# A change to a kernel

A Trainium2 kernel in raw Bass. Each change is traced through the code before it is run; then its result is given, and at the end why.

## The inputs

The reference program's inputs, by name, type and shape:

~~~text
x: float32 [32, 128, 128]
ctx_1024: float32 [32, 77, 128]
mask_1x1xSxS2_ik0: int32 [1, 1, 128, 77]
L0_xattn_W_q: float32 [128, 128]
L0_xattn_b_q: float32 [128]
L0_xattn_W_k: float32 [128, 128]
L0_xattn_b_k: float32 [128]
L0_xattn_W_v: float32 [128, 128]
L0_xattn_b_v: float32 [128]
L0_xattn_W_o: float32 [128, 128]
L0_xattn_b_o: float32 [128]
L0_ffn_Wp: float32 [128, 128]
L0_ffn_sim_matrix: float32 [8, 128]
L0_ffn_temperature: float32 []
L0_ffn_W1: float32 [8, 128, 512]
L0_ffn_b1: float32 [8, 512]
L0_ffn_W2: float32 [8, 512, 128]
L0_ffn_b2: float32 [8, 128]
~~~

## The kernel

This version passes the check below. Parts that the changes do not touch are left out, as marked.

~~~python
import concourse.bass as bass
from concourse import mybir
from contextlib import ExitStack
import math
def xattn_moe_kernel(nc, x, ctx, mask, w_q, b_q, w_k, b_k, w_v, b_v, w_o, b_o,
                     w_p, sim, temp, w1, b1, w2, b2, out):
    f32, bf16, i32, u32 = mybir.dt.float32, mybir.dt.bfloat16, mybir.dt.int32, mybir.dt.uint32
    ALU, ACT, AX = mybir.AluOpType, mybir.ActivationFunctionType, mybir.AxisListType
    NB, S, D = x.shape
    SK = ctx.shape[1]
    NE, _, F = w1.shape
    H = 16
    DH = D // H
    P = 128
    assert S == P and D == P
    NTOK = NB * S
    TOPK = 2
    G = 4
    HG = H // G
    QR = P // G
    HB = 512 // SK
    SCALE = 1.0 / math.sqrt(DH)
    MASKED = -3.0e38
    LN_EPS = 1e-5
    NORM_EPS2 = 1e-24
    FC = F // P
    REGION = NTOK + P
    N_TILES = (NTOK * TOPK + NE * (P - 1)) // P
    SPARE = N_TILES - NTOK * TOPK // P
    ROW = 132
    SKIP = 1 << 20
    RING = 4
    FRING = 8
    N_CONSTS = 15
    AHEAD = 3
    TT = N_TILES + AHEAD
    assert (NE - 1) * FC < 32
    lists = nc.dram_tensor("lists", (NE * REGION + SPARE * P, ROW), f32, kind="Internal").ap()
    results = nc.dram_tensor("results", (TOPK * NTOK, D), f32, kind="Internal").ap()
    est = ExitStack()
    with est:
        def sb(name, shape, dt=f32):
            return est.enter_context(nc.sbuf_tensor(name, shape, dt))
        def sem(name):
            return est.enter_context(nc.semaphore(name))
        identf = sb("identf", [P, P])
# ... lines 47 to 51 left out
        neghalf = sb("neghalf", [P, 1])
        iota_e = sb("iota_e", [P, NE + 1])
        list_base = sb("list_base", [P, NE + 1])
        iota_t = sb("iota_t", [P, TT])
        dests = sb("dests", [P, NB, TOPK], i32)
        fill = sb("fill", [P, ROW])
        wnat = sb("wnat", [P, 5, P])
# ... lines 59 to 106 left out
        mv2 = sb("mv2", [P, 2, 2])
        ve2 = sb("ve2", [P, 2])
        rstd2 = sb("rstd2", [P, 2])
        rows = sb("rows", [P, RING, TOPK, ROW])
# ... lines 111 to 126 left out
        slots = sb("slots", [P, RING, TOPK], i32)
        cnt = sb("cnt", [P, NE])
        cnti = sb("cnti", [P, NE], i32)
        ntil_i = sb("ntil_i", [P, NE], i32)
        ntil = sb("ntil", [P, NE])
        ones8 = sb("ones8", [P, NE])
        cum = sb("cum", [P, NE])
        start9 = sb("start9", [P, NE + 1])
        cmp = sb("cmp", [P, TT, NE + 1])
        texp = sb("texp", [P, TT])
        rbase = sb("rbase", [P, TT])
        tab_w = sb("tab_w", [P, TT], i32)
        bias_at = sb("bias_at", [P, TT])
        tab_b = sb("tab_b", [P, TT], i32)
        tab_r = sb("tab_r", [P, TT], i32)
        tmin = sb("tmin", [P, TT])
        fill_r = sb("fill_r", [P, NE], i32)
        expd = sb("expd", [P, NB])
        den = sb("den", [P, NB])
        p1 = sb("p1", [P, NB])
        p2 = sb("p2", [P, NB])
        xt = sb("xt", [P, FRING, ROW])
# ... lines 149 to 153 left out
        CH = 4
        YRING = 4
        ys = sb("ys", [P, YRING, TOPK, CH, D])
        warm = sb("warm", [P, 1])
        def on_pool(b):
            return b % 8 in (2, 5, 7)
        def summed_before(b, pool):
            return sum(on_pool(n) == pool for n in range(b))
        ps_s = est.enter_context(nc.psum_tensor("ps_s", [P, 3, 512], f32))
        ps_t = est.enter_context(nc.psum_tensor("ps_t", [P, 2, 512], f32))
        ps_a = est.enter_context(nc.psum_tensor("ps_a", [P, 512], f32))
        ps_b = est.enter_context(nc.psum_tensor("ps_b", [P, 512], f32))
        ps_o = est.enter_context(nc.psum_tensor("ps_o", [P, 512], f32))
        l_w, l_sim, l_bqk, l_mask, l_rows, l_w1, l_w2, l_b2 = (
            sem(n) for n in ("l_w", "l_sim", "l_bqk", "l_mask", "l_rows", "l_w1", "l_w2", "l_b2"))
        consts, filled, spare_filled = sem("consts"), sem("filled"), sem("spare_filled")
        wt_done, wt_copied, wpt_copied, simt_copied = (sem(n) for n in ("wt_done", "wt_copied", "wpt_copied", "simt_copied"))
        sim_sqd, sim_inv, sim_dir, simt_done, wgp_done, wgp_copied = (
            sem(n) for n in ("sim_sqd", "sim_inv", "sim_dir", "simt_done", "wgp_done", "wgp_copied"))
# ... lines 173 to 176 left out
        scattered = [sem(f"scattered{r}") for r in range(RING)]
# ... lines 178 to 181 left out
                 "n2_ready rn_ready ginv_ready gv_ready top_ready idx_ready diff_ready ohs_ready sel_ready selsum_ready "
                 "rank_done rk_ready prod_ready slot_ready").split()
        E = {n: sem(n) for n in names}
        cnt_done, ends_ready, tab_step, tab_ready, p_exp, p_step = (
            sem(n) for n in ("cnt_done", "ends_ready", "tab_step", "tab_ready", "p_exp", "p_step"))
        xt_loaded = [sem(f"xt_loaded{r}") for r in range(FRING)]
        returned = [sem(f"returned{r}") for r in range(FRING)]
        fnames = "xtT_done xtT_ready w1c_ready up_done h_ready act_ready down_done eo_ready".split()
        FE = {n: sem(n) for n in fnames}
        y_loaded = [sem(f"y_loaded{r}") for r in range(YRING)]
        sum1, sum2, weighted, pool_sum1, pool_sum2, stored = (
            sem(n) for n in ("sum1", "sum2", "weighted", "pool_sum1", "pool_sum2", "stored"))
        def known(b):
            return isinstance(b, int)
        def after(eng, s, b):
            assert known(b) or b.min_val >= 0
            if not known(b) or b >= 0:
                eng.wait_ge(s, b + 1)
        def settled(eng):
            eng.nop(nofuse=True)
        def after_dma(eng, ring, b, r, n=16):
            assert known(b) or b.min_val >= r
            if not known(b) or b >= 0:
                eng.wait_ge(ring[r], (b - r) * (n // len(ring)) + n)
        def steps(eng, step, first, last, lo, hi, body=RING):
            n = (hi - lo + 1) // body * body
            for i in range(first, lo):
                step(i, i)
            with eng.Fori(lo, lo + n - body + 1, body) as i0:
                for u in range(body):
                    step(i0 + u, lo + u)
            for i in range(lo + n, last + 1):
                step(i, i)
        def has(i, k, n=NB):
            return not known(i) or 0 <= i + k < n
        def at(ap, b):
            return ap[:, b, :] if known(b) else ap[:, bass.ds(b, 1), :].rearrange("p a n -> p (a n)")
        def fill_lists(eng, experts):
            eng.wait_ge(ends_ready, 1)
            for e in experts:
                row = eng.value_load(fill_r[0:1, e:e + 1], min_val=e * REGION, max_val=e * REGION + NTOK)
                eng.dma_start(lists[bass.ds(row, P), :], fill[:, :]).then_inc(spare_filled, 16)
        block = est.enter_context(nc.Block())
        @block.sync
        def _(sp):
            def step(i, m):
                b, r = i, m % RING
                if has(i, 0):
                    after(sp, E["xn_ready"], b - RING)
                    after(sp, E["xb_ready"], b - RING)
                    sp.dma_start(xin[:, r, :], x[b, :, :] if known(b) else x[bass.ds(b, 1), :, :].rearrange("a s d -> (a s) d")
                                 ).then_inc(x_loaded[r], 16)
                    after(sp, E["cT_done"], b - RING)
                    sp.dma_start(cin[0:SK, r, :], ctx[b, :, :] if known(b) else ctx[bass.ds(b, 1), :, :].rearrange("a s d -> (a s) d")
                                 ).then_inc(c_loaded[r], 16)
            step(0, 0)
            sp.dma_start(wnat[:, 1, :], w_k).then_inc(l_w, 16)
            sp.dma_start(wnat[:, 0, :], w_q).then_inc(l_w, 16)
            sp.dma_start(simn[:, :], sim).then_inc(l_sim, 16)
            sp.dma_start(b1n[:, :], b1.rearrange("e (c f) -> (e c) f", f=P)).then_inc(l_sim, 16)
            sp.dma_start(maski[:, :], mask.rearrange("a b q k -> (a b q) k")).then_inc(l_mask, 16)
            for b in range(1, RING):
                step(b, b)
            sp.dma_start(w1s[:, :].rearrange("p (e f) -> p e f", e=NE), w1.rearrange("e d f -> d e f")).then_inc(l_w1, 16)
            sp.dma_start(w2s[:, :].rearrange("p (e c d) -> p e c d", e=NE, c=FC),
                          w2.rearrange("e (c p) d -> p e c d", p=P)).then_inc(l_w2, 16)
            sp.dma_start(b2s[:, :], b2.rearrange("e d -> (e d)").partition_broadcast(P)).then_inc(l_b2, 16)
            steps(sp, step, RING, NB - 1, RING, NB - 1)
            sp.wait_ge(filled, 1)
            for n in range(SPARE):
                sp.dma_start(lists[NE * REGION + n * P:NE * REGION + (n + 1) * P, :], fill[:, :]).then_inc(spare_filled, 16)
            fill_lists(sp, range(0, NE // 2))
            sp.wait_ge(spare_filled, 16 * (SPARE + NE))
            for r in range(RING):
                sp.wait_ge(scattered[r], NB // RING * 16 * TOPK)
            sp.wait_ge(tab_ready, 1)
            def load_tile(j, m):
                r = m % FRING
                after(sp, FE["xtT_done"], j - FRING)
                after_dma(sp, returned, j - FRING, r)
                row = sp.value_load(tab_r[0:1, j:j + 1] if known(j) else tab_r[0:1, bass.ds(j, 1)],
                                    min_val=0, max_val=NE * REGION + (SPARE - 1) * P)
                sp.dma_start(xt[:, r, :], lists[bass.ds(row, P), :]).then_inc(xt_loaded[r], 16)
            steps(sp, load_tile, 0, N_TILES - 1, FRING, N_TILES - 1, FRING)
            for r in range(FRING):
                sp.wait_ge(returned[r], len(range(r, N_TILES, FRING)) * 16)
            res = results.rearrange("(k c t p) d -> c k p t d", k=TOPK, t=CH, p=P)
            def load_results(c):
                for k in range(TOPK):
                    sp.dma_start(ys[:, c % YRING, k, :, :], res[c, k]).then_inc(y_loaded[c % YRING], 16)
            for c in range(YRING):
                load_results(c)
            for c in range(NB // CH):
                sp.wait_ge(sum2, summed_before(CH * (c + 1), False))
                sp.wait_ge(pool_sum2, summed_before(CH * (c + 1), True))
                if c + YRING < NB // CH:
                    load_results(c + YRING)
                sp.dma_start(out[c * CH:(c + 1) * CH, :, :].rearrange("t p d -> p t d"), x2[:, c * CH:(c + 1) * CH, :]
                             ).then_inc(stored, 16)
            sp.wait_ge(stored, 16 * (NB // CH))
        @block.gpsimd
        def _(pool):
            nc.gpsimd.memset(identf[:, :], 0.0).then_inc(consts, 1)
            nc.gpsimd.memset(onesb[:, :], 1.0).then_inc(consts, 1)
            nc.gpsimd.memset(headmask[:, :], 1.0).then_inc(consts, 1)
            nc.gpsimd.memset(neghalf[:, :], -0.5).then_inc(consts, 1)
            nc.gpsimd.memset(fill[:, :], 0.0).then_inc(consts, 1)
            nc.gpsimd.memset(selsum[:, 0, :], 0.0).then_inc(consts, 1)
            pool.wait_ge(consts, 6)
            nc.gpsimd.affine_select(out=identf[:, :], in_=identf[:, :], compare_op=ALU.not_equal, fill=1.0, base=0,
                                    pattern=[[-1, P]], channel_multiplier=1).then_inc(consts, 1)
            nc.gpsimd.affine_select(out=tri[:, :], in_=onesb[:, :], compare_op=ALU.is_gt, fill=0.0, base=0,
                                    pattern=[[1, P]], channel_multiplier=-1).then_inc(consts, 1)
            nc.gpsimd.affine_select(out=headmask[:, :], in_=headmask[:, :], compare_op=ALU.is_ge, fill=0.0, base=0,
                                    pattern=[[-DH, H]], channel_multiplier=1).then_inc(consts, 1)
            pool.wait_ge(consts, 9)
            nc.gpsimd.affine_select(out=headmask[:, :], in_=headmask[:, :], compare_op=ALU.is_ge, fill=0.0, base=DH - 1,
                                    pattern=[[DH, H]], channel_multiplier=-1).then_inc(consts, 1)
            nc.gpsimd.tensor_copy(identb[:, :], identf[:, :]).then_inc(consts, 1)
            nc.gpsimd.iota(iota_e[:, :], [[1, NE + 1]], base=0, channel_multiplier=0,
                           allow_small_or_imprecise_dtypes=True).then_inc(consts, 1)
            nc.gpsimd.iota(list_base[:, :], [[REGION, NE + 1]], base=0, channel_multiplier=0,
                           allow_small_or_imprecise_dtypes=True).then_inc(consts, 1)
            nc.gpsimd.iota(iota_t[:, :], [[1, TT]], base=0, channel_multiplier=0,
                           allow_small_or_imprecise_dtypes=True).then_inc(consts, 1)
            nc.gpsimd.iota(dests[:, :, :], [[P, NB], [NTOK, TOPK]], base=0, channel_multiplier=1).then_inc(consts, 1)
            nc.gpsimd.iota(fill[:, D:D + 1].bitcast(i32), [[1, 1]], base=SKIP, channel_multiplier=0).then_inc(filled, 1)
            pool.wait_ge(consts, N_CONSTS)
            pool.dma_start(bv[:, :], b_v.partition_broadcast(P)).then_inc(l_rows, 16)
            pool.dma_start(bo_row[:, :], b_o.partition_broadcast(P)).then_inc(l_rows, 16)
            pool.dma_start(tempc[:, :], temp.partition_broadcast(P)).then_inc(l_rows, 16)
            pool.wait_ge(sim_sqd, 1)
            nc.gpsimd.tensor_scalar(sim_n2[:, 1:2], sim_n2[:, 0:1], NORM_EPS2, 1.0, ALU.max, ALU.mult).then_inc(sim_inv, 1)
            pool.wait_ge(sim_inv, 1)
            nc.gpsimd.tensor_tensor(sim_n2[:, 2:3], sim_n2[:, 1:2], neghalf[0:NE, :], ALU.pow).then_inc(sim_inv, 1)
            pool.wait_ge(vzero, 4)
            pool.wait_ge(headmask4_ready, 1)
            def step(i, m):
                if has(i, 2):
                    b, r = i + 2, (m + 2) % RING
                    after(pool, E["ln1"], b)
                    settled(pool)
                    nc.gpsimd.tensor_scalar(ve1[:, r:r + 1], mv1[:, r, 1:2], LN_EPS, 1.0, ALU.add, ALU.mult).then_inc(E["var1"], 1)
                    after(pool, E["var1"], b)
                    after(pool, E["xn_ready"], b - RING)
                    nc.gpsimd.tensor_tensor(rstd1[:, r:r + 1], ve1[:, r:r + 1], neghalf[:, :], ALU.pow).then_inc(E["rs1"], 1)
                if has(i, -4):
                    b, r = i - 4, (m - 4) % 2
                    after(pool, E["sq_ready"], b)
                    settled(pool)
                    nc.gpsimd.tensor_scalar(n2c[:, r:r + 1], n2[:, r:r + 1], NORM_EPS2, 1.0, ALU.max, ALU.mult
                                            ).then_inc(E["n2_ready"], 1)
                    after(pool, E["n2_ready"], b)
                    nc.gpsimd.tensor_tensor(rn[:, r:r + 1], n2c[:, r:r + 1], neghalf[:, :], ALU.pow).then_inc(E["rn_ready"], 1)
                    after(pool, E["rn_ready"], b)
                    after(pool, E["gv_ready"], b - 2)
                    nc.gpsimd.tensor_tensor(ginv[:, r:r + 1], rn[:, r:r + 1], invtemp[:, :], ALU.mult
                                            ).then_inc(E["ginv_ready"], 1)
                if has(i, -5):
                    b, r = i - 5, (m - 5) % RING
                    after(pool, E["dest_ready"], b)
                    after(pool, E["xn2_ready"], b)
                    after(pool, E["slot_ready"], b)
                    settled(pool)
                    for k in range(TOPK):
                        nc.gpsimd.indirect_dma_start(lists, bass.IndirectOffsetOnAxis(ap=slots[:, r, k:k + 1], axis=0),
                                                     rows[:, r, k, :], None).then_inc(scattered[r], 16)
                if has(i, -2):
                    b, r = i - 2, (m - 2) % 2
                    after(pool, E["ln2"], b)
                    settled(pool)
                    nc.gpsimd.tensor_scalar(ve2[:, r:r + 1], mv2[:, r, 1:2], LN_EPS, 1.0, ALU.add, ALU.mult).then_inc(E["var2"], 1)
                    after(pool, E["var2"], b)
                    after(pool, E["xn2_ready"], b - 2)
                    nc.gpsimd.tensor_tensor(rstd2[:, r:r + 1], ve2[:, r:r + 1], neghalf[:, :], ALU.pow).then_inc(E["rs2"], 1)
                    r = (m - 2) % RING
                    after_dma(pool, scattered, b - RING, r, 16 * TOPK)
                    settled(pool)
                    d = dests[:, b, :] if known(b) else dests[:, bass.ds(b, 1), :].rearrange("p a n -> p (a n)")
                    nc.gpsimd.tensor_copy(rows[:, r, :, D:D + 1].rearrange("p k o -> p (k o)").bitcast(i32), d
                                          ).then_inc(E["dest_ready"], 1)
                if has(i, 1):
                    b, r = i + 1, (m + 1) % RING
                    after_dma(pool, x_loaded, b, r)
                    nc.gpsimd.tensor_tensor(at(x2, b), xin[:, r, :], bo[:, :], ALU.add).then_inc(E["xb_ready"], 1)
                if has(i, 2):
                    b, r = i + 2, (m + 2) % 2
                    after(pool, E["k_ready"], b)
                    after(pool, E["s1_done"], b - 2)
                    nc.gpsimd.tensor_tensor(kbd[:, r, :, :], kT[:, r, :].unsqueeze(1).to_broadcast([P, HG, SK]),
                                            headmask4[:, :].unsqueeze(2).to_broadcast([P, HG, SK]), ALU.mult
                                            ).then_inc(E["kbd_ready"], 1)
# ... lines 374 to 376 left out
            steps(pool, step, -1, NB + 4, 6, NB - 3)
            def give_back(j, m):
                r = m % FRING
                after(pool, FE["eo_ready"], j)
                settled(pool)
                nc.gpsimd.indirect_dma_start(results, bass.IndirectOffsetOnAxis(ap=xt[:, r, D:D + 1].bitcast(i32), axis=0),
                                             eo[:, r, :], None, bounds_check=TOPK * NTOK - 1, oob_is_err=False
                                             ).then_inc(returned[r], 16)
            steps(pool, give_back, 0, N_TILES - 1, 0, N_TILES - 1, FRING)
            for c in range(NB // CH):
                mine = [b for b in range(c * CH, (c + 1) * CH) if on_pool(b)]
                pool.wait_ge(weighted, TOPK * summed_before(CH * (c + 1), True))
                for b in mine:
                    nc.gpsimd.tensor_tensor(x2[:, b, :], ys[:, c % YRING, 0, b % CH, :], x2[:, b, :], ALU.add).then_inc(pool_sum1, 1)
                for b in mine:
                    pool.wait_ge(pool_sum1, summed_before(b + 1, True))
                    nc.gpsimd.tensor_tensor(x2[:, b, :], ys[:, c % YRING, 1, b % CH, :], x2[:, b, :], ALU.add).then_inc(pool_sum2, 1)
        @block.tensor
        def _(pe):
            pe.wait_ge(l_w, 16 * 5)
            pe.wait_ge(consts, N_CONSTS)
            for n in range(4):
                last = nc.tensor.transpose(ps_t[:, 0, n * P:(n + 1) * P], wnat[:, n, :], identf[:, :])
            last.then_inc(wt_done, 1)
            nc.tensor.transpose(ps_t[:, 1, 0:P], wnat[:, 4, :], identf[:, :])
            pe.wait_ge(l_sim, 16 * 2)
            nc.tensor.transpose(ps_t[:, 1, P:P + NE * FC], b1n[:, :], identf[0:NE * FC, 0:NE * FC]).then_inc(wt_done, 1)
            pe.wait_ge(wt_copied, 1)
            def scores(r, bank, first=True, last=True):
                h0, nh = bank * HB, min(HB, H - bank * HB)
                groups = range(h0 // HG, (h0 + nh - 1) // HG + 1)
# ... lines 408 to 520 left out
            pe.wait_ge(sim_dir, 1)
            nc.tensor.transpose(ps_o[:, 0:NE], simd[:, :], identf[0:NE, 0:NE]).then_inc(simt_done, 1)
            step(-1, -1)
            pe.wait_ge(simt_copied, 1)
            nc.tensor.matmul(ps_o[:, 0:NE], wnat[:, 4, :], simT[:, :], start=True, stop=True).then_inc(wgp_done, 1)
            pe.wait_ge(mask_ready, 1)
            step(0, 0)
# ... lines 528 to 530 left out
            after(pe, E["selsum_ready"], NB - 1)
            after(pe, E["rk_ready"], NB - 1)
            nc.tensor.matmul(ps_b[:, 0:NE], onesb[:, :], selsum[:, NB % 2, :], start=True, stop=True).then_inc(cnt_done, 1)
            pe.wait_ge(l_w2, 16)
            pe.wait_ge(tab_ready, 1)
            ps_x = [ps_a, ps_b]
            ps_e = [ps_o, ps_s[:, 2, :]]
            def tile(j, m):
                if has(j, 2, N_TILES):
                    r, q = m % 2, (m + 2) % FRING
                    after_dma(pe, xt_loaded, j + 2, q)
                    after(pe, FE["xtT_ready"], j)
                    nc.tensor.transpose(ps_x[r][:, 0:P], xt[:, q, 0:D], identf[:, :]).then_inc(FE["xtT_done"], 1)
                if has(j, 1, N_TILES):
                    r = (m + 1) % 2
                    after(pe, FE["xtT_ready"], j + 1)
                    after(pe, FE["w1c_ready"], j + 1)
                    after(pe, FE["h_ready"], j - 1)
                    for c in range(FC):
                        last = nc.tensor.matmul(ps_s[:, r, c * P:(c + 1) * P], w1c[:, r, c * P:(c + 1) * P], xtT[:, r, :],
                                                start=True, stop=True)
                    last.then_inc(FE["up_done"], 1)
                if has(j, -1, N_TILES):
                    r = (m - 1) % 2
                    b = j - 1
                    e = pe.value_load(tab_w[0:1, b:b + 1] if known(b) else tab_w[0:1, bass.ds(b, 1)],
                                      min_val=0, max_val=(NE - 1) * F)
                    after(pe, FE["act_ready"], j - 1)
                    after(pe, FE["eo_ready"], j - 3)
                    for c in range(FC):
                        last = nc.tensor.matmul(ps_e[r][:, 0:D], hT[:, r, c * P:(c + 1) * P], w2s[:, bass.ds(e + c * D, D)],
                                                start=(c == 0), stop=(c == FC - 1))
                    last.then_inc(FE["down_done"], 1)
            steps(pe, tile, -2, N_TILES, 3, N_TILES - 3, FRING)
        @block.scalar
        def _(act):
# ... lines 567 to 581 left out
            def step(i, m):
                r0, r1 = m % 2, (m + 1) % 2
                if has(i, 0):
                    after(act, E["t3_done"], i - 2)
                    after(act, E["rec_ready"], i - 2)
                    after(act, E["max2"], i)
                    for hd in range(2 * HB, H):
                        c = (hd - 2 * HB) * SK
                        last = nc.scalar.activation(pr[:, r0, hd, :], ps_s[:, 2, c:c + SK], ACT.Exp, bias=mx[:, r0, hd:hd + 1],
                                                    accum_out=sums[:, r0, hd:hd + 1])
                    last.then_inc(E["exp2_done"], 1)
                if has(i, 1):
                    after(act, E["xT_done"], i + 1)
                    after(act, E["q_done"], i - 1)
                    nc.scalar.activation(xT[:, r1, :], ps_a[:, 0:P], ACT.Copy).then_inc(E["xT_ready"], 1)
                if has(i, 2):
                    after(act, E["cT_done"], i + 2)
                    after(act, E["v_done"], i)
                    after(act, E["k_done"], i)
                    nc.scalar.activation(cT[:, r0, :], ps_b[:, 0:SK], ACT.Copy).then_inc(E["cT_ready"], 1)
                if has(i, -1):
                    probs_out(i, 0)
                    probs_out(i, 1)
                if has(i, -3):
                    after(act, E["xn2T_done"], i - 3)
                    after(act, E["g_done"], i - 5)
                    nc.scalar.activation(xn2T[:, r1, :], ps_a[:, 0:P], ACT.Copy).then_inc(E["xn2T_ready"], 1)
                if has(i, 2):
                    after(act, E["k_done"], i + 2)
                    after(act, E["kbd_ready"], i)
                    nc.scalar.activation(kT[:, r0, :], ps_b[:, 0:SK], ACT.Identity, bias=bk[:, 0:1]).then_inc(E["k_ready"], 1)
                if has(i, -1):
                    after(act, E["recT_done"], i - 1)
                    after(act, E["cx_ready"], i - 3)
                    nc.scalar.activation(recT[:, r1, :], ps_o[:, P:2 * P], ACT.Copy).then_inc(E["recT_ready"], 1)
                    probs_out(i, 2)
                    probs_out(i, 3)
                if has(i, 1):
                    after(act, E["q_done"], i + 1)
                    after(act, E["s1_done"], i - 1)
                    for g in range(G):
                        rws = slice(g * QR, (g + 1) * QR)
                        last = nc.scalar.activation(qz[rws, r1, g, :], ps_a[rws, 0:P], ACT.Identity, bias=bqs[rws, 0:1], scale=SCALE)
                    last.then_inc(E["q_ready"], 1)
                if has(i, -3):
                    after(act, E["g_done"], i - 3)
                    after(act, E["ginv_ready"], i - 5)
                    after(act, E["sq_ready"], i - 4)
                    nc.scalar.activation(sq_junk[:, :], ps_b[:, 0:D], ACT.Square, accum_out=n2[:, r1:r1 + 1]
                                         ).then_inc(E["sq_ready"], 1)
                    after(act, E["gv_ready"], i - 5)
                    nc.scalar.activation(dots[:, r1, :], ps_b[:, D:D + NE], ACT.Copy).then_inc(E["dots_ready"], 1)
                if has(i, 0):
                    after(act, E["sub1"], i)
                    p = pr[:, r0, 0:2 * HB, :].rearrange("p h k -> p (h k)")
                    nc.scalar.activation(p, p, ACT.Exp).then_inc(E["exp_done"], 1)
# ... lines 638 to 641 left out
            nc.scalar.activation(wg[:, 0:D], ps_t[:, 1, 0:P], ACT.Copy).then_inc(wpt_copied, 1)
            nc.scalar.activation(b1T[:, 0:NE * FC], ps_t[:, 1, P:P + NE * FC], ACT.Copy).then_inc(wpt_copied, 1)
            act.wait_ge(simt_done, 1)
            nc.scalar.activation(simT[:, :], ps_o[:, 0:NE], ACT.Copy).then_inc(simt_copied, 1)
# ... lines 646 to 648 left out
            act.wait_ge(wgp_done, 1)
            nc.scalar.activation(wg[:, D:D + NE], ps_o[:, 0:NE], ACT.Copy).then_inc(wgp_copied, 1)
            steps(act, step, 0, NB + 2, 5, NB - 3)
            act.wait_ge(filled, 1)
            fill_lists(act, range(NE // 2, NE))
            act.wait_ge(E["diff_ready"], NB)
            nc.scalar.activation(expd[:, :], diff[:, :], ACT.Exp).then_inc(p_exp, 1)
            nc.scalar.activation(warm[:, :], neghalf[:, :], ACT.Gelu)
            act.wait_ge(l_w1, 16)
            act.wait_ge(tab_ready, 1)
            def tile(j, m):
                r = m % 2
                if has(j, 2, N_TILES):
                    b = j + 2
                    e = act.value_load(tab_w[0:1, b:b + 1] if known(b) else tab_w[0:1, bass.ds(b, 1)],
                                       min_val=0, max_val=(NE - 1) * F)
                    after(act, FE["up_done"], j)
                    settled(act)
                    nc.scalar.activation(w1c[:, r, :], w1s[:, bass.ds(e, F)], ACT.Copy).then_inc(FE["w1c_ready"], 1)
                if has(j, 0, N_TILES):
                    after(act, FE["h_ready"], j)
                    after(act, FE["down_done"], j - 2)
                    nc.scalar.activation(hT[:, r, :], h[:, r, :], ACT.Gelu).then_inc(FE["act_ready"], 1)
            steps(act, tile, -2, N_TILES - 1, 2, N_TILES - 3, FRING)
            act.wait_ge(p_step, 4)
            for c in range(NB // CH):
                act.wait_ge(y_loaded[c % YRING], (c // YRING + 1) * 16 * TOPK)
                for b in range(c * CH, (c + 1) * CH):
                    if on_pool(b):
# ... lines 678 to 681 left out
        def _(dve):
# ... lines 683 to 692 left out
            def bank(n, nh):
                return ps_s[:, n, 0:nh * SK].rearrange("p (h k) -> p h k", k=SK)
            hs = 2 * HB
            def maximum(i, r, n, hd, nh):
                after(dve, E[f"s{n}_done"], i)
                nc.vector.tensor_reduce(mx[:, r, hd:hd + nh], bank(n, nh), AX.X, ALU.max, negate=True).then_inc(E[f"max{n}"], 1)
# ... lines 699 to 727 left out
                        nc.vector.tensor_reduce(slots[:, r, :], prod[:, :, :], AX.X, ALU.add).then_inc(E["slot_ready"], 1)
# ... lines 729 to 820 left out
            nc.vector.tensor_scalar(negb[:, :, :], maski[:, :].unsqueeze(1).to_broadcast([P, HB, SK]), 0.0, MASKED,
                                    ALU.is_equal, ALU.mult).then_inc(mask_ready, 1)
            nc.vector.tensor_scalar(maskn[:, :], maski[:, :], 0.0, None, ALU.not_equal).then_inc(mask_step, 1)
            dve.wait_ge(mask_step, 1)
            nc.vector.tensor_reduce(anyk[:, 0:1], maskn[:, :], AX.X, ALU.max).then_inc(mask_step, 1)
            dve.wait_ge(mask_step, 2)
            nc.vector.reciprocal(anyk[:, 1:2], anyk[:, 0:1]).then_inc(mask_step, 1)
            dve.wait_ge(mask_step, 3)
            nc.vector.tensor_scalar(anyk[:, 2:3], anyk[:, 1:2], 0.0, None, ALU.mult).then_inc(mask_step, 1)
            dve.wait_ge(mask_step, 4)
            dve.wait_ge(l_rows, 16 * 3)
            nc.vector.reciprocal(invtemp[:, :], tempc[:, :]).then_inc(itemp, 1)
            nc.vector.tensor_scalar(bo[:, :], bo_row[:, :], anyk[:, 2:3], None, ALU.add).then_inc(bo_ready, 1)
            steps(dve, step, -1, NB + 4, 6, NB - 4)
            n_steps = [0]
            def link(ins):
                n_steps[0] += 1
                ins.then_inc(tab_step, 1)
                dve.wait_ge(tab_step, n_steps[0])
            dve.wait_ge(cnt_done, 1)
            link(nc.vector.tensor_copy(cnt[:, :], ps_b[:, 0:NE]))
            nc.vector.tensor_tensor(fill_r[:, :], cnt[:, :], list_base[:, 0:NE], ALU.add).then_inc(ends_ready, 1)
            link(nc.vector.tensor_scalar(cnti[:, :], cnt[:, :], float(P - 1), None, ALU.add))
            link(nc.vector.tensor_scalar(ntil_i[:, :], cnti[:, :], P.bit_length() - 1, None, ALU.arith_shift_right))
            link(nc.vector.tensor_copy(ntil[:, :], ntil_i[:, :]))
            link(nc.vector.tensor_tensor_scan(cum[:, :], ones8[:, :], ntil[:, :], 0.0, ALU.mult, ALU.add))
            link(nc.vector.tensor_tensor(cmp[:, :, 0:NE], iota_t[:, :].unsqueeze(2).to_broadcast([P, TT, NE]),
                                         cum[:, :].unsqueeze(1).to_broadcast([P, TT, NE]), ALU.is_ge))
            link(nc.vector.tensor_reduce(texp[:, :], cmp[:, :, 0:NE], AX.X, ALU.add))
            link(nc.vector.tensor_scalar(tmin[:, :], texp[:, :], float(NE - 1), float(F), ALU.min, ALU.mult))
            link(nc.vector.tensor_copy(tab_w[:, :], tmin[:, :]))
            link(nc.vector.tensor_scalar(bias_at[:, :], tmin[:, :], float(FC) / F, None, ALU.mult))
            link(nc.vector.tensor_copy(tab_b[:, 0:AHEAD], bias_at[:, 0:AHEAD]))
            link(nc.vector.scalar_tensor_tensor(tab_b[:, AHEAD:TT], bias_at[:, 0:TT - AHEAD], 32.0, bias_at[:, AHEAD:TT],
                                                ALU.mult, ALU.add))
            link(nc.vector.tensor_copy(start9[:, 0:1], list_base[:, 0:1]))
            link(nc.vector.scalar_tensor_tensor(start9[:, 1:NE + 1], cum[:, :], -float(P), list_base[:, 1:NE + 1],
                                                ALU.mult, ALU.add))
            link(nc.vector.tensor_tensor(cmp[:, :, :], texp[:, :].unsqueeze(2).to_broadcast([P, TT, NE + 1]),
                                         iota_e[:, :].unsqueeze(1).to_broadcast([P, TT, NE + 1]), ALU.is_equal))
            link(nc.vector.tensor_tensor(cmp[:, :, :], cmp[:, :, :], start9[:, :].unsqueeze(1).to_broadcast([P, TT, NE + 1]),
                                         ALU.mult))
            link(nc.vector.tensor_reduce(rbase[:, :], cmp[:, :, :], AX.X, ALU.add))
            nc.vector.scalar_tensor_tensor(tab_r[:, :], iota_t[:, :], float(P), rbase[:, :], ALU.mult, ALU.add).then_inc(tab_ready, 1)
            dve.wait_ge(E["diff_ready"], NB)
            nc.vector.memset(den[:, :], 1.0).then_inc(p_step, 1)
            dve.wait_ge(p_exp, 1)
            dve.wait_ge(p_step, 1)
            nc.vector.tensor_tensor(den[:, :], den[:, :], expd[:, :], ALU.add).then_inc(p_step, 1)
            dve.wait_ge(p_step, 2)
            nc.vector.reciprocal(p1[:, :], den[:, :]).then_inc(p_step, 1)
            dve.wait_ge(p_step, 3)
            nc.vector.tensor_tensor(p2[:, :], expd[:, :], p1[:, :], ALU.mult).then_inc(p_step, 1)
            dve.wait_ge(tab_ready, 1)
            dve.wait_ge(wpt_copied, 2)
            dve.wait_ge(l_b2, 16)
# ... lines 877 to 894 left out
                    nc.vector.tensor_copy(xtT[:, r, :], ps_x[r][:, 0:P]).then_inc(FE["xtT_ready"], 1)
# ... lines 896 to 915 left out
_INS = ['x', 'ctx_1024', 'mask_1x1xSxS2_ik0', 'L0_xattn_W_q', 'L0_xattn_b_q', 'L0_xattn_W_k', 'L0_xattn_b_k',
        'L0_xattn_W_v', 'L0_xattn_b_v', 'L0_xattn_W_o', 'L0_xattn_b_o', 'L0_ffn_Wp', 'L0_ffn_sim_matrix',
        'L0_ffn_temperature', 'L0_ffn_W1', 'L0_ffn_b1', 'L0_ffn_W2', 'L0_ffn_b2']
_OUTS = [((32, 128, 128), 'float32')]
def kernel(**inputs):
# ... lines 921 to 926 left out
    for name in _INS:
        a = _np.ascontiguousarray(inputs[name])
        arrays[f"in_{name}_dram"] = a
        args.append(nc.dram_tensor(f"in_{name}_dram", a.shape, _mybir.dt.from_np(a.dtype), kind="ExternalInput").ap())
    for i, (shape, dtype) in enumerate(_OUTS):
        dt = _mybir.dt.from_np(_np.dtype(dtype))
        args.append(nc.dram_tensor(f"out_{i}_dram", shape, dt, kind="ExternalOutput").ap())
# ... lines 934 to 938 left out
~~~

## The check

Each version is built for the chip and then run in the instruction-level simulator with its race detector on. The run must end, and the outputs must be finite and agree with the reference within bounds. A version can fail by a data race, a semaphore race, a deadlock, NaN or inf, wrong values, a read of memory that it has not written, or a refusal by the build. The simulator fills memory that was never written with NaN and refuses most reads of bytes that still belong to an earlier tile.

## Change 1, to the kernel above

~~~diff
--- before.py
+++ after.py
@@ -24,9 +24,8 @@
     LN_EPS = 1e-5
     NORM_EPS2 = 1e-24
     FC = F // P
-    REGION = NTOK + P
+    REGION = P + NTOK
     N_TILES = (NTOK * TOPK + NE * (P - 1)) // P
-    SPARE = N_TILES - NTOK * TOPK // P
     ROW = 132
     SKIP = 1 << 20
     RING = 4
@@ -35,7 +34,7 @@
     AHEAD = 3
     TT = N_TILES + AHEAD
     assert (NE - 1) * FC < 32
-    lists = nc.dram_tensor("lists", (NE * REGION + SPARE * P, ROW), f32, kind="Internal").ap()
+    lists = nc.dram_tensor("lists", (NE * REGION, ROW), f32, kind="Internal").ap()
     results = nc.dram_tensor("results", (TOPK * NTOK, D), f32, kind="Internal").ap()
     est = ExitStack()
     with est:
@@ -52,7 +51,7 @@
         neghalf = sb("neghalf", [P, 1])
         iota_e = sb("iota_e", [P, NE + 1])
         list_base = sb("list_base", [P, NE + 1])
-        iota_t = sb("iota_t", [P, TT])
+        iota_p = sb("iota_p", [P, 1])
         dests = sb("dests", [P, NB, TOPK], i32)
         fill = sb("fill", [P, ROW])
         wnat = sb("wnat", [P, 5, P])
@@ -131,16 +130,18 @@
         ntil = sb("ntil", [P, NE])
         ones8 = sb("ones8", [P, NE])
         cum = sb("cum", [P, NE])
-        start9 = sb("start9", [P, NE + 1])
-        cmp = sb("cmp", [P, TT, NE + 1])
-        texp = sb("texp", [P, TT])
-        rbase = sb("rbase", [P, TT])
-        tab_w = sb("tab_w", [P, TT], i32)
-        bias_at = sb("bias_at", [P, TT])
-        tab_b = sb("tab_b", [P, TT], i32)
-        tab_r = sb("tab_r", [P, TT], i32)
-        tmin = sb("tmin", [P, TT])
-        fill_r = sb("fill_r", [P, NE], i32)
+        starts = sb("starts", [P, 2, NE + 1])
+        cmp = sb("cmp", [P, NE])
+        texp = sb("texp", [P, 1])
+        oh_t = sb("oh_t", [P, NE + 1])
+        start_oh = sb("start_oh", [P, 2, NE + 1])
+        start = sb("start", [P, 2])
+        first = sb("first", [P, 1])
+        cols = sb("cols", [P, 2])
+        tab_w = sb("tab_w", [1, TT], i32)
+        bias_at = sb("bias_at", [1, TT])
+        tab_b = sb("tab_b", [1, TT], i32)
+        tab_r = sb("tab_r", [1, TT], i32)
         expd = sb("expd", [P, NB])
         den = sb("den", [P, NB])
         p1 = sb("p1", [P, NB])
@@ -166,7 +167,7 @@
         ps_o = est.enter_context(nc.psum_tensor("ps_o", [P, 512], f32))
         l_w, l_sim, l_bqk, l_mask, l_rows, l_w1, l_w2, l_b2 = (
             sem(n) for n in ("l_w", "l_sim", "l_bqk", "l_mask", "l_rows", "l_w1", "l_w2", "l_b2"))
-        consts, filled, spare_filled = sem("consts"), sem("filled"), sem("spare_filled")
+        consts, filled, prefilled = sem("consts"), sem("filled"), sem("prefilled")
         wt_done, wt_copied, wpt_copied, simt_copied = (sem(n) for n in ("wt_done", "wt_copied", "wpt_copied", "simt_copied"))
         sim_sqd, sim_inv, sim_dir, simt_done, wgp_done, wgp_copied = (
             sem(n) for n in ("sim_sqd", "sim_inv", "sim_dir", "simt_done", "wgp_done", "wgp_copied"))
@@ -182,8 +183,8 @@
                  "n2_ready rn_ready ginv_ready gv_ready top_ready idx_ready diff_ready ohs_ready sel_ready selsum_ready "
                  "rank_done rk_ready prod_ready slot_ready").split()
         E = {n: sem(n) for n in names}
-        cnt_done, ends_ready, tab_step, tab_ready, p_exp, p_step = (
-            sem(n) for n in ("cnt_done", "ends_ready", "tab_step", "tab_ready", "p_exp", "p_step"))
+        cnt_done, tab_step, cols_ready, cols_T, rows_ready, tab_ready, p_exp, p_step = (
+            sem(n) for n in ("cnt_done", "tab_step", "cols_ready", "cols_T", "rows_ready", "tab_ready", "p_exp", "p_step"))
         xt_loaded = [sem(f"xt_loaded{r}") for r in range(FRING)]
         returned = [sem(f"returned{r}") for r in range(FRING)]
         fnames = "xtT_done xtT_ready w1c_ready up_done h_ready act_ready down_done eo_ready".split()
@@ -216,11 +217,6 @@
             return not known(i) or 0 <= i + k < n
         def at(ap, b):
             return ap[:, b, :] if known(b) else ap[:, bass.ds(b, 1), :].rearrange("p a n -> p (a n)")
-        def fill_lists(eng, experts):
-            eng.wait_ge(ends_ready, 1)
-            for e in experts:
-                row = eng.value_load(fill_r[0:1, e:e + 1], min_val=e * REGION, max_val=e * REGION + NTOK)
-                eng.dma_start(lists[bass.ds(row, P), :], fill[:, :]).then_inc(spare_filled, 16)
         block = est.enter_context(nc.Block())
         @block.sync
         def _(sp):
@@ -246,21 +242,20 @@
             sp.dma_start(w2s[:, :].rearrange("p (e c d) -> p e c d", e=NE, c=FC),
                           w2.rearrange("e (c p) d -> p e c d", p=P)).then_inc(l_w2, 16)
             sp.dma_start(b2s[:, :], b2.rearrange("e d -> (e d)").partition_broadcast(P)).then_inc(l_b2, 16)
+            sp.wait_ge(filled, 1)
+            for e in range(NE):
+                sp.dma_start(lists[e * REGION:e * REGION + P, :], fill[:, :]).then_inc(prefilled, 16)
             steps(sp, step, RING, NB - 1, RING, NB - 1)
-            sp.wait_ge(filled, 1)
-            for n in range(SPARE):
-                sp.dma_start(lists[NE * REGION + n * P:NE * REGION + (n + 1) * P, :], fill[:, :]).then_inc(spare_filled, 16)
-            fill_lists(sp, range(0, NE // 2))
-            sp.wait_ge(spare_filled, 16 * (SPARE + NE))
+            sp.wait_ge(prefilled, 16 * NE)
             for r in range(RING):
                 sp.wait_ge(scattered[r], NB // RING * 16 * TOPK)
-            sp.wait_ge(tab_ready, 1)
+            sp.wait_ge(rows_ready, 1)
             def load_tile(j, m):
                 r = m % FRING
                 after(sp, FE["xtT_done"], j - FRING)
                 after_dma(sp, returned, j - FRING, r)
                 row = sp.value_load(tab_r[0:1, j:j + 1] if known(j) else tab_r[0:1, bass.ds(j, 1)],
-                                    min_val=0, max_val=NE * REGION + (SPARE - 1) * P)
+                                    min_val=0, max_val=NE * REGION - P)
                 sp.dma_start(xt[:, r, :], lists[bass.ds(row, P), :]).then_inc(xt_loaded[r], 16)
             steps(sp, load_tile, 0, N_TILES - 1, FRING, N_TILES - 1, FRING)
             for r in range(FRING):
@@ -300,9 +295,9 @@
             nc.gpsimd.tensor_copy(identb[:, :], identf[:, :]).then_inc(consts, 1)
             nc.gpsimd.iota(iota_e[:, :], [[1, NE + 1]], base=0, channel_multiplier=0,
                            allow_small_or_imprecise_dtypes=True).then_inc(consts, 1)
-            nc.gpsimd.iota(list_base[:, :], [[REGION, NE + 1]], base=0, channel_multiplier=0,
+            nc.gpsimd.iota(list_base[:, :], [[REGION, NE + 1]], base=P, channel_multiplier=0,
                            allow_small_or_imprecise_dtypes=True).then_inc(consts, 1)
-            nc.gpsimd.iota(iota_t[:, :], [[1, TT]], base=0, channel_multiplier=0,
+            nc.gpsimd.iota(iota_p[:, :], [[1, 1]], base=0, channel_multiplier=1,
                            allow_small_or_imprecise_dtypes=True).then_inc(consts, 1)
             nc.gpsimd.iota(dests[:, :, :], [[P, NB], [NTOK, TOPK]], base=0, channel_multiplier=1).then_inc(consts, 1)
             nc.gpsimd.iota(fill[:, D:D + 1].bitcast(i32), [[1, 1]], base=SKIP, channel_multiplier=0).then_inc(filled, 1)
@@ -316,6 +311,30 @@
             nc.gpsimd.tensor_tensor(sim_n2[:, 2:3], sim_n2[:, 1:2], neghalf[0:NE, :], ALU.pow).then_inc(sim_inv, 1)
             pool.wait_ge(vzero, 4)
             pool.wait_ge(headmask4_ready, 1)
+            def scatter(i, m):
+                if has(i, -5):
+                    b, r = i - 5, (m - 5) % RING
+                    after(pool, E["dest_ready"], b)
+                    after(pool, E["xn2_ready"], b)
+                    after(pool, E["slot_ready"], b)
+                    settled(pool)
+                    for k in range(TOPK):
+                        nc.gpsimd.indirect_dma_start(lists, bass.IndirectOffsetOnAxis(ap=slots[:, r, k:k + 1], axis=0),
+                                                     rows[:, r, k, :], None).then_inc(scattered[r], 16)
+            def second_rstd(b, n):
+                r = n % 2
+                after(pool, E["ln2"], b)
+                settled(pool)
+                nc.gpsimd.tensor_scalar(ve2[:, r:r + 1], mv2[:, r, 1:2], LN_EPS, 1.0, ALU.add, ALU.mult).then_inc(E["var2"], 1)
+                after(pool, E["var2"], b)
+                after(pool, E["xn2_ready"], b - 2)
+                nc.gpsimd.tensor_tensor(rstd2[:, r:r + 1], ve2[:, r:r + 1], neghalf[:, :], ALU.pow).then_inc(E["rs2"], 1)
+                r = n % RING
+                after_dma(pool, scattered, b - RING, r, 16 * TOPK)
+                settled(pool)
+                d = dests[:, b, :] if known(b) else dests[:, bass.ds(b, 1), :].rearrange("p a n -> p (a n)")
+                nc.gpsimd.tensor_copy(rows[:, r, :, D:D + 1].rearrange("p k o -> p (k o)").bitcast(i32), d
+                                      ).then_inc(E["dest_ready"], 1)
             def step(i, m):
                 if has(i, 2):
                     b, r = i + 2, (m + 2) % RING
@@ -337,29 +356,13 @@
                     after(pool, E["gv_ready"], b - 2)
                     nc.gpsimd.tensor_tensor(ginv[:, r:r + 1], rn[:, r:r + 1], invtemp[:, :], ALU.mult
                                             ).then_inc(E["ginv_ready"], 1)
-                if has(i, -5):
-                    b, r = i - 5, (m - 5) % RING
-                    after(pool, E["dest_ready"], b)
-                    after(pool, E["xn2_ready"], b)
-                    after(pool, E["slot_ready"], b)
-                    settled(pool)
-                    for k in range(TOPK):
-                        nc.gpsimd.indirect_dma_start(lists, bass.IndirectOffsetOnAxis(ap=slots[:, r, k:k + 1], axis=0),
-                                                     rows[:, r, k, :], None).then_inc(scattered[r], 16)
+                last_tiles = known(i) and i >= NB
+                if not last_tiles:
+                    scatter(i, m)
                 if has(i, -2):
-                    b, r = i - 2, (m - 2) % 2
-                    after(pool, E["ln2"], b)
-                    settled(pool)
-                    nc.gpsimd.tensor_scalar(ve2[:, r:r + 1], mv2[:, r, 1:2], LN_EPS, 1.0, ALU.add, ALU.mult).then_inc(E["var2"], 1)
-                    after(pool, E["var2"], b)
-                    after(pool, E["xn2_ready"], b - 2)
-                    nc.gpsimd.tensor_tensor(rstd2[:, r:r + 1], ve2[:, r:r + 1], neghalf[:, :], ALU.pow).then_inc(E["rs2"], 1)
-                    r = (m - 2) % RING
-                    after_dma(pool, scattered, b - RING, r, 16 * TOPK)
-                    settled(pool)
-                    d = dests[:, b, :] if known(b) else dests[:, bass.ds(b, 1), :].rearrange("p a n -> p (a n)")
-                    nc.gpsimd.tensor_copy(rows[:, r, :, D:D + 1].rearrange("p k o -> p (k o)").bitcast(i32), d
-                                          ).then_inc(E["dest_ready"], 1)
+                    second_rstd(i - 2, m - 2)
+                if last_tiles:
+                    scatter(i, m)
                 if has(i, 1):
                     b, r = i + 1, (m + 1) % RING
                     after_dma(pool, x_loaded, b, r)
@@ -531,6 +534,9 @@
             after(pe, E["selsum_ready"], NB - 1)
             after(pe, E["rk_ready"], NB - 1)
             nc.tensor.matmul(ps_b[:, 0:NE], onesb[:, :], selsum[:, NB % 2, :], start=True, stop=True).then_inc(cnt_done, 1)
+            pe.wait_ge(cols_ready, 1)
+            nc.tensor.transpose(ps_a[0:1, 0:P], cols[:, 0:1], identf[:, :])
+            nc.tensor.transpose(ps_a[0:1, P:2 * P], cols[:, 1:2], identf[:, :]).then_inc(cols_T, 1)
             pe.wait_ge(l_w2, 16)
             pe.wait_ge(tab_ready, 1)
             ps_x = [ps_a, ps_b]
@@ -649,8 +655,6 @@
             act.wait_ge(wgp_done, 1)
             nc.scalar.activation(wg[:, D:D + NE], ps_o[:, 0:NE], ACT.Copy).then_inc(wgp_copied, 1)
             steps(act, step, 0, NB + 2, 5, NB - 3)
-            act.wait_ge(filled, 1)
-            fill_lists(act, range(NE // 2, NE))
             act.wait_ge(E["diff_ready"], NB)
             nc.scalar.activation(expd[:, :], diff[:, :], ACT.Exp).then_inc(p_exp, 1)
             nc.scalar.activation(warm[:, :], neghalf[:, :], ACT.Gelu)
@@ -837,31 +841,37 @@
                 n_steps[0] += 1
                 ins.then_inc(tab_step, 1)
                 dve.wait_ge(tab_step, n_steps[0])
+            link(nc.vector.memset(starts[:, 1, NE:NE + 1], 0.0))
             dve.wait_ge(cnt_done, 1)
             link(nc.vector.tensor_copy(cnt[:, :], ps_b[:, 0:NE]))
-            nc.vector.tensor_tensor(fill_r[:, :], cnt[:, :], list_base[:, 0:NE], ALU.add).then_inc(ends_ready, 1)
             link(nc.vector.tensor_scalar(cnti[:, :], cnt[:, :], float(P - 1), None, ALU.add))
             link(nc.vector.tensor_scalar(ntil_i[:, :], cnti[:, :], P.bit_length() - 1, None, ALU.arith_shift_right))
             link(nc.vector.tensor_copy(ntil[:, :], ntil_i[:, :]))
             link(nc.vector.tensor_tensor_scan(cum[:, :], ones8[:, :], ntil[:, :], 0.0, ALU.mult, ALU.add))
-            link(nc.vector.tensor_tensor(cmp[:, :, 0:NE], iota_t[:, :].unsqueeze(2).to_broadcast([P, TT, NE]),
-                                         cum[:, :].unsqueeze(1).to_broadcast([P, TT, NE]), ALU.is_ge))
-            link(nc.vector.tensor_reduce(texp[:, :], cmp[:, :, 0:NE], AX.X, ALU.add))
-            link(nc.vector.tensor_scalar(tmin[:, :], texp[:, :], float(NE - 1), float(F), ALU.min, ALU.mult))
-            link(nc.vector.tensor_copy(tab_w[:, :], tmin[:, :]))
-            link(nc.vector.tensor_scalar(bias_at[:, :], tmin[:, :], float(FC) / F, None, ALU.mult))
+            nc.vector.tensor_copy(starts[:, 0, 0:1], list_base[:, 0:1]).then_inc(tab_step, 1)
+            nc.vector.scalar_tensor_tensor(starts[:, 0, 1:NE + 1], cum[:, :], -float(P), list_base[:, 1:NE + 1],
+                                           ALU.mult, ALU.add).then_inc(tab_step, 1)
+            nc.vector.scalar_tensor_tensor(starts[:, 1, 0:NE], cnt[:, :], -float(P), list_base[:, 0:NE],
+                                           ALU.add, ALU.add).then_inc(tab_step, 1)
+            n_steps[0] += 3
+            link(nc.vector.tensor_scalar(cmp[:, :], cum[:, :], iota_p[:, 0:1], None, ALU.is_le))
+            link(nc.vector.tensor_reduce(texp[:, :], cmp[:, :], AX.X, ALU.add))
+            nc.vector.tensor_scalar(cols[:, 0:1], texp[:, :], float(NE - 1), float(F), ALU.min, ALU.mult).then_inc(tab_step, 1)
+            n_steps[0] += 1
+            link(nc.vector.tensor_scalar(oh_t[:, :], iota_e[:, :], texp[:, 0:1], None, ALU.is_equal))
+            link(nc.vector.tensor_tensor(start_oh[:, :, :], starts[:, :, :], oh_t[:, :].unsqueeze(1).to_broadcast([P, 2, NE + 1]),
+                                         ALU.mult))
+            link(nc.vector.tensor_reduce(start[:, :], start_oh[:, :, :], AX.X, ALU.add))
+            link(nc.vector.scalar_tensor_tensor(first[:, :], iota_p[:, :], float(P), start[:, 0:1], ALU.mult, ALU.add))
+            nc.vector.tensor_tensor(cols[:, 1:2], first[:, :], start[:, 1:2], ALU.min).then_inc(cols_ready, 1)
+            dve.wait_ge(cols_T, 1)
+            nc.vector.tensor_copy(tab_r[:, :], ps_a[0:1, P:P + TT]).then_inc(rows_ready, 1)
+            nc.vector.tensor_copy(tab_w[:, :], ps_a[0:1, 0:TT]).then_inc(tab_step, 1)
+            n_steps[0] += 1
+            link(nc.vector.tensor_scalar(bias_at[:, :], ps_a[0:1, 0:TT], float(FC) / F, None, ALU.mult))
             link(nc.vector.tensor_copy(tab_b[:, 0:AHEAD], bias_at[:, 0:AHEAD]))
-            link(nc.vector.scalar_tensor_tensor(tab_b[:, AHEAD:TT], bias_at[:, 0:TT - AHEAD], 32.0, bias_at[:, AHEAD:TT],
-                                                ALU.mult, ALU.add))
-            link(nc.vector.tensor_copy(start9[:, 0:1], list_base[:, 0:1]))
-            link(nc.vector.scalar_tensor_tensor(start9[:, 1:NE + 1], cum[:, :], -float(P), list_base[:, 1:NE + 1],
-                                                ALU.mult, ALU.add))
-            link(nc.vector.tensor_tensor(cmp[:, :, :], texp[:, :].unsqueeze(2).to_broadcast([P, TT, NE + 1]),
-                                         iota_e[:, :].unsqueeze(1).to_broadcast([P, TT, NE + 1]), ALU.is_equal))
-            link(nc.vector.tensor_tensor(cmp[:, :, :], cmp[:, :, :], start9[:, :].unsqueeze(1).to_broadcast([P, TT, NE + 1]),
-                                         ALU.mult))
-            link(nc.vector.tensor_reduce(rbase[:, :], cmp[:, :, :], AX.X, ALU.add))
-            nc.vector.scalar_tensor_tensor(tab_r[:, :], iota_t[:, :], float(P), rbase[:, :], ALU.mult, ALU.add).then_inc(tab_ready, 1)
+            nc.vector.scalar_tensor_tensor(tab_b[:, AHEAD:TT], bias_at[:, 0:TT - AHEAD], 32.0, bias_at[:, AHEAD:TT],
+                                           ALU.mult, ALU.add).then_inc(tab_ready, 1)
             dve.wait_ge(E["diff_ready"], NB)
             nc.vector.memset(den[:, :], 1.0).then_inc(p_step, 1)
             dve.wait_ge(p_exp, 1)
~~~

### Trace

1. The hunks in order.
 - `REGION` keeps its value; `SPARE` goes, and `lists` shrinks to `NE * REGION` rows.
 - `iota_t` becomes `iota_p` [P,1].
 - The table buffers become column buffers, plus `tab_w`, `bias_at`, `tab_b` and `tab_r` at [1,TT].
 - Semaphores: `spare_filled` and `ends_ready` go; `prefilled`, `cols_ready`, `cols_T` and `rows_ready` come.
 - `fill_lists` is removed on SP and ACT. SP prefills P rows at the head of each region early, and waits `rows_ready` before its tile loads.
 - `list_base` starts at P.
 - Pool's scatter and second rstd become functions, and swap order when `i >= NB`.
 - PE gains two transposes into bank `ps_a`.
 - DVE's table arithmetic is rewritten.

2. Sizes. x gives NB=32 and P=D=128, so NTOK=4096 and REGION=4224. The names `ones8` and `start9` suggest NE=8; then N_TILES = (8192+1016)//128 = 71 and TT = 74. Is one partition per tile enough? 74 ≤ 128, so yes. SBUF use falls, since `cmp` loses TT*(NE+1) floats per partition.

3. Layout of `lists`. Region e holds filler at e*4224..+127 and tokens from e*4224+128. At most 4096 tokens choose one expert, so the last row is e*4224+4223. The printed slot reduction is `tensor_reduce(slots[:, r, :], prod...)`; the product's inputs are left out, so only the use of `list_base` under its unchanged name is visible. The old fill start, `cnt + list_base`, shows that token rows were counted from `list_base`, and that matches the shift by P.

4. Can a tile read unwritten rows? `starts[:,0,e]` = base_e − 128*tiles before e, and `starts[:,1,e]` = cnt − 128 + base_e. The row is min(128t + starts0, starts1).
 - cnt=300, first tile of e: base_e, with rows base_e..+127 all tokens. Second tile: base_e+128. Third: min(base_e+256, base_e+172) = base_e+172, ending at token 299.
 - cnt=5: base_e−123, which is 123 filler rows and five tokens.
 - cnt=0 gets no tile.
 - A spare tile has texp=8; `starts[:,1,8]` is memset to 0 and the other term is positive, so row 0, all filler with index SKIP, which `bounds_check=TOPK * NTOK - 1, oob_is_err=False` drops.
 - Maximum: 7*4224+128+4096−128 = 33664 = `NE * REGION - P`, the asserted bound.

5. Are the rows landed before the loads? SP waits `prefilled` ≥ 128, that is eight DMAs of 16, then each `scattered[r]` ≥ 8*32 = 256, then `rows_ready`. The full counts cover every DMA, as the Trainium skill's DMA page requires. Prefills and scatters touch disjoint rows, so they need no mutual order. Moving `sp.wait_ge(filled, 1)` ahead of the loop is harmless: Pool reaches the `filled` increment after waiting only on its own `consts` increments.

6. `consts`: 6 memsets, 3 selects, then headmask, identb, iota_e, list_base, iota_p and dests make 15 = `N_CONSTS`. The replacement of one iota keeps the count.

7. DVE chain. `tab_step`: starts memset 1, cnt 2, cnti 3, ntil_i 4, ntil 5, cum 6. Three unlinked writes of `starts` make 9; the `cmp` link waits 10, so `starts` is complete. texp 11; cols[:,0:1] takes 12 unlinked; oh_t waits 13; start_oh 14; start 15; first 16. The min reads `first` and `start` after that wait. Every increment is DVE's, so no foreign increment can satisfy these waits. `is_le` on cum against iota_p equals the old `is_ge` the other way round. The [P,1] scalars are fp32 and in SBUF.

8. PE handoff. `cols_ready` comes from the write of column 1; column 0 was already waited for at 13. Output [1,128] with stationary [128,1] and moving identity [128,128] is fp32 into one bank, columns 0..255. A transpose overwrites, so no stale accumulation matters. Values up to 33664 are exact in fp32.

9. Who still uses `ps_a`? ACT's printed readers copy xT, q and xn2T. The counts on which DVE's `cols` rest come after `selsum_ready` and `rk_ready` of NB−1. Routing of the last tile comes from its logits and so from its xn2T copy; the middle of that chain is left out. The next writer is `tile(-2)`, transposing into `ps_x[0]` after `tab_ready`. Does that overtake DVE's reads? tab_r, tab_w and bias_at precede, and the bias_at link waits 18 counting tab_w's 17. The tab_r read is earlier on the same strict FIFO engine, with a completed successor. No bank conflict appears.

10. Table readers. SP reads only `tab_r`, incremented by its own write. ACT and PE wait `tab_ready`, which follows the waits for tab_w, and both read `tab_w[0:1, ...]`. tab_b's second half carries `tab_ready`; its first half was linked. The DVE `tile` that reads tab_b is left out. Row 0 is all that a scalar load needs, but its index is not visible.

11. Deadlock by the Pool swap? At i=32, `second_rstd(30)` waits scattered of b=26, issued at i=31. At i=33 it handles b=31 and waits b=27, issued at i=32 after the rstd. So each awaited scatter is already queued. The ring slot of rows is 2 for b=30 while scatter(27) uses 3; at i=33 slot 3 is rewritten after 27 landed. The loop body covers i=6..29, where `known(i)` is false, so the old order stays. DVE's own waits for ln2 are left out; nothing printed makes ln2(30) need scatter(27).

12. A deadlock between PE and DVE? PE issues the count matmul, then waits `cols_ready`; DVE waits `cnt_done`, then supplies it, then waits `cols_T`. PE needs nothing else in between. No cycle exists.

13. Overlapped tiles. In the example, rows 172..255 of an expert lie in two tiles, j and j+1, and both `give_back` DMAs write the same rows of `results`. The Trainium skill's DMA page says that two DMAs on one engine are not ordered in their writes, and Pool does not wait `returned` between them. So is there a race? Two unordered writes to the same DRAM rows do exist. Their bytes are equal: the same list row, the same expert weights and a row-independent computation, so either order leaves the right value, and readers wait for all `returned`. Whether the detector counts two scatters issued on one Pool queue, at run-time addresses, is not stated. The old scatters into `lists` ran beside SP's fills of the same tensor, so whole-tensor conservatism is not what it applies.

14. Forecast weighing. Arithmetic, bounds, counts and waits hold. The riskiest new access is the repeated write of `results`; its values are the same, and `sp.wait_ge(returned[r], ...)` orders the final reads, but nothing orders the two writes. A data race report is the main alternative; passing is the more likely result.

Verdict before the run: it passes the check (chance of passing: 71 in 100).

### Result

The version failed with a data race.

~~~text
RaceCondition: Single-core race (core 0)
WRITE(results) without proper synchronization with prior op WRITE(results) that updates returned5 to 16, but this WRITE only waited on returned5 >= 0. Both are SDMA packets (numbered per (queue, engine) ring, over the whole run, in the order their producers registered them): prior is packet #72 on SWDGE queue 0 (qPoolDynamic) engine 2; current is packet #73 on SWDGE queue 0 (qPoolDynamic) engine 0: different SDMA engines of one queue, and nothing but a waited semaphore orders packets across engines. Remedy: wait the earlier DMA's semaphore before issuing the later one, or keep every packet of  [cut]
Prior Instruction I-1241 :  PL DMACopy out=[dt.float32@results_set:[[128, 8192], [1, 128]]] in=[dt.float32@eo_set+640:[[1024, 128], [1, 128]], dt.int32@xt_set+788:[[1056, 128], [1, 1]], R[Pool_val_8191_1239]] queue=qPoolDynamic mode=Copy oob_is_err=False cce_op=AluOpType.bypass single_packet=False ant_dge_precooked=False  update:S[returned5]+=16
Current Instruction I-1248 :  PL DMACopy out=[dt.float32@results_set:[[128, 8192], [1, 128]]] in=[dt.float32@eo_set+768:[[1024, 128], [1, 128]], dt.int32@xt_set+920:[[1056, 128], [1, 1]], R[Pool_val_8191_1246]] queue=qPoolDynamic mode=Copy oob_is_err=False cce_op=AluOpType.bypass single_packet=False ant_dge_precooked=False  update:S[returned6]+=16
~~~

## Trying a fix

Step 13 already found this fault: the unordered double write of `results` is I-1241 (`returned5`, engine 2) against I-1248 (`returned6`, engine 0), with only `returned5 >= 0` waited. The message's remedy is cut. Each `give_back` has to wait for the previous tile's full count.

~~~diff
--- before.py
+++ after.py
@@ -382,9 +382,10 @@
                 r = m % FRING
                 after(pool, FE["eo_ready"], j)
+                after_dma(pool, returned, j - 1, (m - 1) % FRING)
                 settled(pool)
                 nc.gpsimd.indirect_dma_start(results, bass.IndirectOffsetOnAxis(ap=xt[:, r, D:D + 1].bitcast(i32), axis=0),
                                              eo[:, r, :], None, bounds_check=TOPK * NTOK - 1, oob_is_err=False
                                              ).then_inc(returned[r], 16)
-            steps(pool, give_back, 0, N_TILES - 1, 0, N_TILES - 1, FRING)
+            steps(pool, give_back, 0, N_TILES - 1, 1, N_TILES - 1, FRING)
             for c in range(NB // CH):
                 mine = [b for b in range(c * CH, (c + 1) * CH) if on_pool(b)]
~~~

Only the last tile of an expert is shifted back, and by fewer than 128 rows, so it overlaps tile j-1 alone; the new wait orders that pair. Starting the loop at 1 keeps `b.min_val >= r` true: j-1 starts at u and its slot is u. Tile 0 waits for nothing. The awaited DMA is already issued, so no cycle arises. What remains is a fault hidden later, in left-out readers of the [1,TT] tables or in the values. Chance of passing: 88 in 100.

The patched version passed the check.

The run confirms that waiting for the previous tile's full count closes the reported race; the patched version was not run on a chip. The patch cures the fault but adds order: "Each `give_back` has to wait" is too broad, since only an expert's clamped tile after another of its tiles shares destinations. It gives up the overlap of consecutive scatters into `results`; the rest of the change stays. The loop's start at 1 was not tested alone.

## Why change 1 failed

The deciding rule, in both the message and the Trainium skill's DMA page, is that one queue does not order two DMAs' writes across its engines: the later one needs an order such as a wait on the earlier one's completion semaphore. Equal bytes do not replace that order. In the passing kernel tiles began 128 rows apart and the tail was `SKIP` filler, so real destinations were disjoint.

On a chip (not run) both writes should carry the same bytes, from the same list row and expert, and SP waits every `returned` before reading. Likely only the checker objects, although DVE's tile code is not printed.

The trace in hindsight. Step 13 reached the fault and step 14 then discounted it. "Their bytes are equal" answers whether the values are right, not whether the accesses are ordered; the check lists a data race separately from wrong values. The doubt about run-time addresses could be narrowed, though not closed, from the passing kernel. Its neighbouring `give_back` scatters into `results` had no wait between them either and passed, which rules out a whole-tensor comparison; it fits a check made on the rows actually written, and equally a detector that ignores such scatters. Only the failing run decides between the two.

Nor was the overlap rare. With 8192 entries over eight experts (NE inferred from names), some expert gets at least 1024, and no overlap occurs only if every count above 128 is a multiple of 128.

Step 13 cites ordering on one engine; the pair lay on two, where the same page says nothing orders DMAs at all. The trace's counts for `tab_step`, `consts`, `prefilled` and the Pool swap recount correctly, and the patched version passes with those lines unchanged. One figure in step 2 is too large: `cmp` goes from TT*(NE+1) floats per partition to NE, so it does not lose all TT*(NE+1). The conclusion that SBUF use falls is unaffected.

To carry over. When a change makes tiles overlap instead of padding them, check every scatter indexed by the tile's rows: two DMAs that write the same row need to be ordered, for example by a wait on the earlier one's semaphore, or a masked duplicate, even when both write equal values.
